# Two layers of attention and mixture-of-experts feed-forward over 32 batches

A Trainium2 kernel in raw Bass, and a series of changes to it. Each change is traced through the code, then its result is given.

Each attention layer first projects eight groups of four batches and splits the fp32 queries and keys into three bf16 parts. The sync engine stacks those parts into a four-slot buffer, and the scalar engine's DMA queue stages each batch from there into a four-deep ring, `q_st` and `k_st`. For each batch the tensor engine computes scores (`p1`), the vector engine takes negated maxima, and these return as three extra query rows so that a second score pass (`p2`) feeds the exponential already shifted. The value matmul carries a column of ones that yields the softmax denominators. Each engine runs its own instruction stream, and inside a layer the ordering between engines and DMAs comes from counted semaphores such as `stacked`, `staged`, `nm_rows` and `exps`.

## The inputs

The reference program's inputs, by name, type and shape:

~~~text
x: float32 [32, 128, 128]
ctx_1024: float32 [32, 128, 128]
L0_xattn_Wq: float32 [128, 128]
L0_xattn_Wk: float32 [128, 128]
L0_xattn_Wv: float32 [128, 128]
L0_xattn_Wo: float32 [128, 128]
L0_ffn_norm_weight: float32 [128]
L0_ffn_router_w: float32 [8, 128]
L0_ffn_sw1: float32 [128, 512]
L0_ffn_sb1: float32 [512]
L0_ffn_sw2: float32 [512, 128]
L0_ffn_sb2: float32 [128]
L0_ffn_ew1: float32 [8, 128, 512]
L0_ffn_eb1: float32 [8, 512]
L0_ffn_ew2: float32 [8, 512, 128]
L0_ffn_eb2: float32 [8, 128]
L1_xattn_w_q: float32 [128, 128]
L1_xattn_w_k: float32 [128, 128]
L1_xattn_w_v: float32 [128, 128]
L1_xattn_w_o: float32 [128, 128]
L1_ffn_Wg: float32 [8, 128]
L1_ffn_ln_scale: float32 [8, 128]
L1_ffn_ln_bias: float32 [8, 128]
L1_ffn_W1: float32 [8, 128, 32]
L1_ffn_b1: float32 [8, 32]
L1_ffn_W2: float32 [8, 32, 128]
L1_ffn_b2: float32 [8, 128]
~~~

## The kernel

This version passes the check below. Parts that the changes do not touch are left out, as marked.

~~~python
from contextlib import ExitStack
import numpy as np
import concourse.bass as bass
from concourse import mybir
P = 128
B = 32
H, D = 16, 8
BLK = 8
GB = 4
G = B // GB
GT = GB * P
E0, HID = 8, 512
NE = E0 + 1
HB = HID // P
E1, H1 = 8, 32
SLOTS = 4
RING = 4
Q_TERMS = (0, 0, 0, 1, 1, 2)
K_TERMS = (0, 1, 2, 0, 1, 0)
TERM_ROWS = 8 * len(Q_TERMS)
SCORE_ROWS = TERM_ROWS + 3
CONSTS = 6
SCALE = float(1.0 / np.sqrt(np.float32(D)))
EPS_LN, EPS_RMS, EPS_TOP = 1e-5, 1e-8, 1e-6
ALU = mybir.AluOpType
ACT = mybir.ActivationFunctionType
F32 = mybir.dt.float32
BF16 = mybir.dt.bfloat16
U32 = mybir.dt.uint32
AX = mybir.AxisListType.X
def wait(eng, sem, value):
    if not (isinstance(value, int) and value <= 0):
        eng.wait_ge(sem, value)
def group_steps(eng, step):
    step(0, 0)
    step(0, 1)
    with eng.Fori(1, G // 2 - 1) as i:
        step(i, 0)
        step(i, 1)
    step(G // 2 - 1, 0)
    step(G // 2 - 1, 1)
def has_group(i, par, ahead):
    return not isinstance(i, int) or 2 * i + par + ahead < G
def batch_steps(eng, step):
    for k in range(RING):
        step(0, k)
    with eng.Fori(1, B // RING - 1) as i:
        for k in range(RING):
            step(i, k)
# ... lines 50 to 53 left out
class Kernel:
# ... lines 55 to 58 left out
    def sb(self, name, shape, dtype=F32):
        return self.ctx.enter_context(self.nc.sbuf_tensor(name, shape, dtype))
    def sem(self, name):
        self.open_sems.append(self.nc.alloc_semaphore(name=name))
        return self.open_sems[-1]
    def renew_semaphores(self):
        self.nc.clear_and_free_semaphores(self.open_sems)
        self.open_sems = []
        self.nc.all_engine_barrier()
    def wait_apart(self, eng, *counts):
        counts = [(sem, value if isinstance(value, int) else eng.to_reg(value)) for sem, value in counts]
        eng.wait_ge(self.const_done, CONSTS)
        for sem, value in counts:
            wait(eng, sem, value)
    def sems(self, prefix, names):
        return {n: self.sem(f"{prefix}_{n}") for n in names.split()}
    def build(self):
        nc = self.nc
        with self.ctx:
# ... lines 78 to 80 left out
            self.big = self.sb("big", [P, 2 * SLOTS * BLK * GT // 2])
            big16 = self.big[:].bitcast(BF16).rearrange("p (w s n) -> p w s n", w=2, s=SLOTS)
            self.stack = [big16[:, w] for w in range(2)]
            self.scratch = self.sb("scratch", [P, RING * 2 * BLK * P // 2])
            sc = self.scratch[:]
            self.c_in = sc[:, 0:2 * GT].rearrange("p (r n) -> p r n", r=2)
            self.cT = sc[:, 2 * GT:4 * GT].rearrange("p (r n) -> p r n", r=2)
            self.xT = sc[:, 4 * GT:6 * GT].rearrange("p (r n) -> p r n", r=2)
            self.xn = sc[:, 6 * GT:7 * GT]
            self.hat = sc[:, 7 * GT:8 * GT]
            st = sc.bitcast(BF16).rearrange("p (r w b t) -> p r w b t", r=RING, w=2, b=BLK)
            self.q_st = [st[:, r, 0] for r in range(RING)]
            self.k_st = [st[:, r, 1] for r in range(RING)]
            self.temp = self.sb("temp", [P, 4, GT])
            self.attn_w = self.sb("attn_w", [P, 6, P])
            self.rope_t = self.sb("rope_t", [P, 2, P])
            self.ident = self.sb("ident", [P, P])
            self.ident16 = self.sb("ident16", [P, P], BF16)
            self.half = self.sb("half", [P, 8])
            self.iota8 = self.sb("iota8", [P, 8])
            self.psum = self.ctx.enter_context(nc.psum_tensor("psum", [P, 8, 512], F32))
            self.consts()
            self.attention(0)
            self.ffn0()
            self.renew_semaphores()
            self.attention(1)
            self.ffn1()
    def consts(self):
        nc = self.nc
        done = self.const_done = nc.alloc_semaphore(name="const_done")
        ii = self.sb("iota_int", [P, 8], mybir.dt.int32)
        with nc.Block() as block:
            @block.gpsimd
            def _(pool):
                nc.gpsimd.memset(self.ident[:], 0.0).then_inc(done, 1)
                pool.wait_ge(done, 1)
                nc.gpsimd.affine_select(out=self.ident[:], in_=self.ident[:], compare_op=ALU.not_equal, fill=1.0,
                                        base=0, pattern=[[-1, P]], channel_multiplier=1).then_inc(done, 1)
                nc.gpsimd.iota(ii[:], pattern=[[1, 8]], base=0, channel_multiplier=0).then_inc(done, 1)
                pool.wait_ge(done, 3)
                nc.gpsimd.tensor_copy(self.ident16[:], self.ident[:]).then_inc(done, 1)
                nc.gpsimd.tensor_copy(self.iota8[:], ii[:]).then_inc(done, 1)
                nc.gpsimd.memset(self.half[:], -0.5).then_inc(done, 1)
    def transpose_in(self, pe, bank, src, **kw):
        for j in range(GB):
            last = self.nc.tensor.transpose(self.psum[:, bank, j * P:(j + 1) * P], src[:, j * P:(j + 1) * P],
                                            self.ident[:])
        return last
    def attention(self, l):
        nc, ps = self.nc, self.psum
        rope = l == 0
        s = self.sems(f"a{l}", """w_in ones_set stats mv veps rstd xn xn_tr c_tr xT cT q_mm qs_mm k_mm ks_mm v_mm
            t1 t2 rot high rest mid low v_out stacked pv_zero p1 negmax split_a split_b split_c split nm_tr nm_out
            p2 exps v_st pv u_out u_tr den y y_tr yT o_mm x_add""")
        x_in = [self.sem(f"a{l}_x_in{r}") for r in range(2)]
        c_in = [self.sem(f"a{l}_c_in{r}") for r in range(2)]
        staged = [self.sem(f"a{l}_staged{r}") for r in range(RING)]
        nm_rows = [self.sem(f"a{l}_nm_rows{r}") for r in range(2)]
        with ExitStack() as local:
            def sb(name, shape, dtype=F32):
                return local.enter_context(nc.sbuf_tensor(f"a{l}_{name}", shape, dtype))
            bn = sb("bn", [P, GB, 6])
            mv = sb("mv", [P, GB, 2])
            veps = sb("veps", [P, GB])
            rstd = sb("rstd", [P, GB])
# ... lines 146 to 159 left out
            XN_BANK, C_BANK, Q_BANK, QS_BANK, K_BANK, KS_BANK, V_BANK = range(7)
# ... lines 161 to 164 left out
            with nc.Block() as block:
                @block.sync
                def _(sp):
                    sp.dma_start(self.attn_w[:], self.ins[f"attn_w{l}"]).then_inc(s["w_in"], 16)
                    if rope:
                        sp.dma_start(self.rope_t[:], self.ins["rope"]).then_inc(s["w_in"], 16)
                    def stack(g, slot, first):
                        sp.wait_ge(s["high"], 2 * g + 2)
                        sp.wait_ge(s["mid"], 2 * g + 2)
                        sp.wait_ge(s["low"], 2 * g + 2)
                        if first:
                            sp.wait_ge(s["ones_set"], g + 1)
                        else:
                            self.wait_apart(sp, *((staged[r], 32 * (g - SLOTS + 1)) for r in range(RING)))
                        wait(sp, s["stacked"], 16 * 24 * g)
                        for w, terms in enumerate((Q_TERMS, K_TERMS)):
                            for par in range(2):
                                for t, part in enumerate(terms):
                                    r0 = 64 * par + 8 * t
                                    sp.dma_start(self.stack[w][r0:r0 + 8, slot],
                                                 self.parts[w][64 * par:64 * par + 64, part, bass.ts(g, GT)],
                                                 ).then_inc(s["stacked"], 16)
                    for g in range(SLOTS):
                        stack(g, g, True)
                    with sp.Fori(SLOTS, G) as g:
                        stack(g, g - SLOTS, False)
                @block.gpsimd
                def _(pool):
                    def ones(g):
                        for w in range(2):
                            last = nc.gpsimd.memset(self.stack[w][:, g].bitcast(F32),
                                                    float(np.array([0x3F803F80], np.uint32).view(np.float32)[0]))
                        last.then_inc(s["ones_set"], 1)
                    def inverse_std(g):
                        self.wait_apart(pool, (s["mv"], g + 1))
                        nc.gpsimd.tensor_scalar(veps[:], mv[:, :, 1], EPS_LN, None, ALU.add).then_inc(s["veps"], 1)
                        pool.wait_ge(s["veps"], g + 1)
                        nc.gpsimd.tensor_tensor(rstd[:], veps[:], self.half[:, 0:GB], ALU.pow).then_inc(s["rstd"], 1)
                    def low(n, w, g):
                        pool.wait_ge(s["mid"], n + 1)
                        nc.gpsimd.tensor_tensor(self.parts[w][:, 2, bass.ts(g, GT)], rest,
                                                self.parts[w][:, 1, bass.ts(g, GT)], ALU.subtract).then_inc(s["low"], 1)
                    ones(0)
                    inverse_std(0)
                    def project(i, par):
                        g = 2 * i + par
                        if has_group(i, par, 1):
                            inverse_std(g + 1)
                        low(2 * g, 0, g)
                        low(2 * g + 1, 1, g)
                    group_steps(pool, project)
                    for g in range(1, SLOTS):
                        ones(g)
                    for r in range(2):
                        last = nc.gpsimd.memset(v_st[:, r, :, D:D + 1], 1.0)
                    last.then_inc(s["v_st"], 1)
                    pool.wait_ge(s["v_out"], G)
                    def step(i, k):
                        b = 4 * i + k
                        p1, p2 = has_batch(i, k, 0), has_batch(i, k, -2)
                        if has_batch(i, k, -1):
                            r = (k - 1) % 2
                            self.wait_apart(pool, (s["nm_out"], b))
                            for par in range(2):
                                pool.dma_start(self.q_st[(k - 1) % RING][64 * par + TERM_ROWS:64 * par + SCORE_ROWS]
                                               .rearrange("p b t -> p (b t)"),
                                               nm_T[24 * par:24 * par + 24, r]).then_inc(nm_rows[r], 16)
                        if p2:
                            self.wait_apart(pool, (s["pv"], 2 * (b - 3)))
                            nc.gpsimd.tensor_copy(v_st[:, k % 2, :, 0:D],
                                                  self.v[:, b - 2].rearrange("p (h d) -> p h d", h=H),
                                                  ).then_inc(s["v_st"], 1)
                        if p1:
                            r = k % 2
                            self.wait_apart(pool, (s["negmax"], 2 * b + 2), (s["nm_tr"], b - 1))
                            nc.gpsimd.tensor_copy(nm_parts[:, r, :, 0], negmax[:, r]).then_inc(s["split_a"], 1)
                            pool.wait_ge(s["split_a"], b + 1)
                            nc.gpsimd.tensor_tensor(nm_rest[:], negmax[:, r], nm_parts[:, r, :, 0],
                                                    ALU.subtract).then_inc(s["split_b"], 1)
                            self.wait_apart(pool, (s["split_b"], b + 1))
                            nc.gpsimd.tensor_copy(nm_parts[:, r, :, 1], nm_rest[:]).then_inc(s["split_c"], 1)
                            pool.wait_ge(s["split_c"], b + 1)
                            nc.gpsimd.tensor_tensor(nm_parts[:, r, :, 2], nm_rest[:], nm_parts[:, r, :, 1],
                                                    ALU.subtract).then_inc(s["split"], 1)
                    batch_steps(pool, step)
                @block.scalar
                def _(act):
# ... lines 252 to 257 left out
                    def inputs(g, par):
# ... lines 259 to 265 left out
                        nc.scalar.activation(self.cT[:, par], ps[:, C_BANK], ACT.Copy).then_inc(s["cT"], 1)
                    def split(n, w, g):
                        src = rot if rope else ps[:, (Q_BANK, K_BANK)[w]]
                        act.wait_ge(s["rot"] if rope else s[("q_mm", "k_mm")[w]], n + 1 if rope else g + 1)
                        nc.scalar.activation(self.parts[w][:, 0, bass.ts(g, GT)], src, ACT.Copy).then_inc(s["high"], 1)
                        act.wait_ge(s["rest"], n + 1)
                        nc.scalar.activation(self.parts[w][:, 1, bass.ts(g, GT)], rest, ACT.Copy).then_inc(s["mid"], 1)
                    load(0, 0)
                    load(1, 1)
                    inputs(0, 0)
                    def project(i, par):
# ... lines 277 to 279 left out
                            load(g + 2, par)
                        if has_group(i, par, 1):
                            inputs(g + 1, 1 - par)
                        split(2 * g, 0, g)
                        split(2 * g + 1, 1, g)
                        act.wait_ge(s["v_mm"], g + 1)
                        nc.scalar.activation(self.v[:, bass.ts(g, GB)], four(ps[:, V_BANK]), ACT.Copy,
                                             ).then_inc(s["v_out"], 1)
                    group_steps(act, project)
                    def stage(i, k):
                        act.wait_ge(s["stacked"], 16 * 24 * (i + 1))
                        slot = i % SLOTS
                        for w, dst in enumerate((self.q_st, self.k_st)):
                            act.dma_start(dst[k], self.stack[w][:, slot].rearrange("p (b j t) -> p j b t", b=BLK,
                                          j=GB)[:, k]).then_inc(staged[k], 16)
                    act.wait_ge(s["v_mm"], G)
                    act.wait_ge(s["low"], 2 * G)
                    stage(0, 0)
                    stage(0, 1)
                    def step(i, k):
                        b = 4 * i + k
                        p1, p2 = has_batch(i, k, 0), has_batch(i, k, -2)
                        if has_batch(i, k, -1):
                            r = (k - 1) % 2
                            act.wait_ge(s["nm_tr"], b)
                            if has_batch(i, k, -3):
                                act.wait_ge(nm_rows[r], 32 * (2 * i + (k - 3) // 2 + 1))
                            nc.scalar.activation(nm_T[:, r], tail16[0:TERM_ROWS, 0:P], ACT.Copy).then_inc(s["nm_out"], 1)
                        def exp(unit):
                            n = 2 * (b - 2) + unit
                            act.wait_ge(s["p2"], n + 1)
                            wait(act, s["pv"], n - 1)
                            nc.scalar.activation(pt[:, unit].rearrange("p a b t -> p (a b t)"),
                                                 ps[:, P2_BANK + 2 * unit:P2_BANK + 2 * unit + 2]
                                                 .rearrange("p a n -> p (a n)"),
                                                 ACT.Exp, scale=SCALE).then_inc(s["exps"], 1)
                        if p2:
                            exp(0)
                        if has_batch(i, k, -3):
                            act.wait_ge(s["y_tr"], b - 2)
                            wait(act, s["o_mm"], b - 3)
                            nc.scalar.activation(yT[:], ps[:, TAIL_BANK, 0:P], ACT.Copy).then_inc(s["yT"], 1)
                        if p2:
                            exp(1)
                        if has_batch(i, k, 2):
                            stage(i + (k + 2) // 4, (k + 2) % 4)
                        if p2:
                            act.wait_ge(s["pv"], 2 * (b - 2) + 2)
                            wait(act, s["u_tr"], b - 2)
                            nc.scalar.activation(u[:], four(ps[:, PV_BANK]), ACT.Copy).then_inc(s["u_out"], 1)
                    batch_steps(act, step)
                @block.vector
                def _(dve):
# ... lines 333 to 349 left out
                    def remainder(n, w, g):
                        mm, mms = (("q_mm", "qs_mm"), ("k_mm", "ks_mm"))[w]
                        banks = ((Q_BANK, QS_BANK), (K_BANK, KS_BANK))[w]
                        if rope:
                            dve.wait_ge(s[mm], g + 1)
                            nc.vector.tensor_tensor(four(t1), four(ps[:, banks[0]]), cos4, ALU.mult).then_inc(s["t1"], 1)
                            dve.wait_ge(s[mms], g + 1)
                            nc.vector.tensor_tensor(four(t2), four(ps[:, banks[1]]), sin4, ALU.mult).then_inc(s["t2"], 1)
                            dve.wait_ge(s["t1"], n + 1)
                            dve.wait_ge(s["t2"], n + 1)
                            wait(dve, s["high"], n)
                            nc.vector.tensor_tensor(rot, t1, t2, ALU.add).then_inc(s["rot"], 1)
                            dve.wait_ge(s["rot"], n + 1)
                        src = rot if rope else ps[:, banks[0]]
                        dve.wait_ge(s["high"], n + 1)
                        wait(dve, s["low"], n)
                        nc.vector.tensor_tensor(rest, src, self.parts[w][:, 0, bass.ts(g, GT)],
                                                ALU.subtract).then_inc(s["rest"], 1)
                    dve.wait_ge(s["w_in"], 32 if rope else 16)
                    norm(0, 0, 1)
                    def project(i, par):
                        g = 2 * i + par
                        if has_group(i, par, 1):
                            norm(g + 1, 1 - par, i + (par + 1) // 2 + 1)
                        remainder(2 * g, 0, g)
                        remainder(2 * g + 1, 1, g)
                    group_steps(dve, project)
                    dve.wait_ge(s["v_out"], G)
                    nc.vector.memset(ps[:, PV_BANK], 0.0).then_inc(s["pv_zero"], 1)
                    def step(i, k):
                        b = 4 * i + k
                        r = k % 2
                        def maxima(unit):
                            dve.wait_ge(s["p1"], 2 * b + unit + 1)
                            if unit == 0:
                                wait(dve, s["split"], b - 1)
                            nc.vector.tensor_reduce(negmax[:, r, :, 4 * unit:4 * unit + 4],
                                                    ps[:, P1_BANK:P1_BANK + 2].rearrange("p a (b t) -> p a b t", b=4),
                                                    AX, ALU.max, negate=True).then_inc(s["negmax"], 1)
                        if has_batch(i, k, 0):
                            maxima(0)
                        if has_batch(i, k, -3):
                            dve.wait_ge(s["u_tr"], b - 2)
                            sums = ps[:, TAIL_BANK].rearrange("p (h n) -> p h n", h=H)
                            nc.vector.reciprocal(rden[:], sums[:, :, D]).then_inc(s["den"], 1)
                            dve.wait_ge(s["den"], b - 2)
                            wait(dve, s["y_tr"], b - 3)
                            nc.vector.tensor_tensor(y[:].rearrange("p (h d) -> p h d", h=H), sums[:, :, 0:D],
                                                    rden[:].unsqueeze(2).to_broadcast([P, H, D]),
                                                    ALU.mult).then_inc(s["y"], 1)
                        if has_batch(i, k, 0):
                            maxima(1)
                        if has_batch(i, k, -3):
                            dve.wait_ge(s["o_mm"], b - 2)
                            nc.vector.tensor_tensor(self.x[:, b - 3], ps[:, TAIL_BANK, P:2 * P], self.x[:, b - 3],
                                                    ALU.add).then_inc(s["x_add"], 1)
                    batch_steps(dve, step)
                @block.tensor
                def _(pe):
                    def transposes(g, par, loads):
# ... lines 410 to 414 left out
                        self.transpose_in(pe, C_BANK, self.c_in[:, par]).then_inc(s["c_tr"], 1)
                    def project_one(bank, weight, rhs, done):
                        nc.tensor.matmul(ps[:, bank], weight, rhs, start=True, stop=True).then_inc(s[done], 1)
                    pe.wait_ge(s["w_in"], 32 if rope else 16)
                    transposes(0, 0, 1)
                    def project(i, par):
                        g = 2 * i + par
                        pe.wait_ge(s["xT"], g + 1)
                        wait(pe, s["rest"], 2 * g)
                        project_one(Q_BANK, w_q, self.xT[:, par], "q_mm")
                        if rope:
                            project_one(QS_BANK, w_qs, self.xT[:, par], "qs_mm")
                        if has_group(i, par, 1):
                            transposes(g + 1, 1 - par, i + (par + 1) // 2 + 1)
                        pe.wait_ge(s["cT"], g + 1)
                        project_one(K_BANK, w_k, self.cT[:, par], "k_mm")
                        if rope:
                            project_one(KS_BANK, w_ks, self.cT[:, par], "ks_mm")
                        wait(pe, s["v_out"], g)
                        for j in range(GB):
                            last = nc.tensor.matmul(ps[:, V_BANK, j * P:(j + 1) * P], self.cT[:, par, j * P:(j + 1) * P],
                                                    w_v, start=True, stop=True)
                        last.then_inc(s["v_mm"], 1)
                    group_steps(pe, project)
                    pe.wait_ge(s["rest"], 2 * G)
                    pe.wait_ge(s["pv_zero"], 1)
                    def step(i, k):
                        b = 4 * i + k
                        r2 = (k - 2) % RING
                        def scores(bank, unit, stat, mov, rows):
                            for j in range(4):
                                for par in range(2):
                                    r0, blk = 64 * par, 4 * unit + j
                                    last = nc.tensor.matmul(ps[:, bank + par, j * P:(j + 1) * P],
                                                            stat[r0:r0 + rows, blk], mov[r0:r0 + rows, blk],
                                                            start=True, stop=True)
                            return last
                        def p1(unit):
                            if unit == 0:
                                pe.wait_ge(staged[k], 32 * (i + 1))
                            wait(pe, s["negmax"], 2 * b + unit)
                            scores(P1_BANK, unit, self.q_st[k], self.k_st[k], TERM_ROWS).then_inc(s["p1"], 1)
                        def p2(unit):
                            if unit == 0:
                                pe.wait_ge(nm_rows[k % 2], 32 * (2 * i + (k - 2) // 2 + 1))
                            wait(pe, s["exps"], 2 * (b - 3) + unit + 1)
                            scores(P2_BANK + 2 * unit, unit, self.k_st[r2], self.q_st[r2], SCORE_ROWS
                                   ).then_inc(s["p2"], 1)
                        def pv(unit):
                            n = 2 * (b - 2) + unit
                            if unit == 0:
                                pe.wait_ge(s["v_st"], b)
                                wait(pe, s["u_out"], b - 2)
                            pe.wait_ge(s["exps"], n + 1)
                            for par in range(2):
                                for j in range(4):
                                    last = nc.tensor.matmul(ps[32 * j:32 * j + D + 1, PV_BANK,
                                                               (2 * par + unit) * P:(2 * par + unit + 1) * P],
                                                            v_st[:, k % 2, 8 * par + 4 * unit + j],
                                                            pt[:, unit, par, j], start=True, stop=True,
# ... lines 475 to 478 left out
                        if has_batch(i, k, -1):
                            self.wait_apart(pe, (s["split"], b), (s["x_add"], b - 3))
                            nc.tensor.transpose(tail16[0:TERM_ROWS, 0:P],
                                                nm_parts[:, (k - 1) % 2].rearrange("p a n b -> p (a n b)"),
                                                self.ident16[:]).then_inc(s["nm_tr"], 1)
                        if has_batch(i, k, -2):
                            p2(0)
                        if has_batch(i, k, -3):
                            pe.wait_ge(s["u_out"], b - 2)
                            if has_batch(i, k, -1):
                                pe.wait_ge(s["nm_out"], b)
                            wait(pe, s["x_add"], b - 3)
                            for n in range(4):
# ... lines 492 to 509 left out
    def ffn0(self):
# ... lines 511 to 513 left out
        UP_BANK, DOWN_BANK, T_BANK, MISC_BANK = 0, 4, 6, 7
# ... lines 515 to 517 left out
        with ExitStack() as local:
            def sb(name, shape, dtype=F32):
                return local.enter_context(nc.sbuf_tensor(f"f0_{name}", shape, dtype))
# ... lines 521 to 548 left out
            with nc.Block() as block:
                @block.sync
                def _(sp):
                    for dst, name in ((b1, "f0_b1"), (b2, "f0_b2"), (rw, "f0_rw"), (nw, "f0_nw")):
                        sp.dma_start(dst[:], self.ins[name]).then_inc(s["small_in"], 16)
                    sp.dma_start(w1, self.ins["f0_w1"]).then_inc(s["w1_in"], 16)
                    sp.dma_start(w2, self.ins["f0_w2"]).then_inc(s["w2_in"], 16)
                @block.gpsimd
                def _(pool):
                    def roots(g):
                        self.wait_apart(pool, (s["mv"], g + 1))
                        nc.gpsimd.tensor_scalar(veps[:], mv[:, :, 1], EPS_LN, None, ALU.add).then_inc(s["veps"], 1)
                        pool.wait_ge(s["veps"], g + 1)
                        nc.gpsimd.tensor_tensor(rstd[:], veps[:], self.half[:, 0:GB], ALU.pow).then_inc(s["rstd"], 1)
                        self.wait_apart(pool, (s["sq"], g + 1))
                        nc.gpsimd.tensor_scalar(sveps[:], sq[:], 1.0 / P, EPS_RMS, ALU.mult, ALU.add,
                                                ).then_inc(s["sveps"], 1)
                        pool.wait_ge(s["sveps"], g + 1)
                        nc.gpsimd.tensor_tensor(srstd[:], sveps[:], self.half[:, 0:GB], ALU.pow,
                                                ).then_inc(s["srstd"], 1)
                    with pool.Fori(0, G) as g:
                        roots(g)
                @block.scalar
                def _(act):
# ... lines 573 to 598 left out
                    def step(i, par):
                        g = 2 * i + par
                        for e in range(NE):
                            n = NE * g + e
                            for hb in range(HB):
                                act.wait_ge(s["up"], HB * n + hb + 1)
                                if hb == 0:
                                    wait(act, s["down"], n - 1)
                                nc.scalar.activation(hid[:, (par + e) % 2, hb], ps[:, UP_BANK + hb], ACT.Relu,
                                                     bias=b1[:, HB * e + hb:HB * e + hb + 1]).then_inc(s["relu"], 1)
                            if has_group(i, par, 1):
                                if e == 1:
                                    squares(g + 1)
                                if e == 4:
                                    copy_xT(g + 1, 1 - par)
                                if e == 6:
                                    probs(g + 1)
                                if e == 8:
                                    copy_combT(g + 1, 1 - par)
                    group_steps(act, step)
                @block.vector
                def _(dve):
                    def norm1(g):
                        for j in range(GB):
                            last = nc.vector.bn_stats(bn[:, j], self.x[:, 4 * g + j])
                        last.then_inc(s["stats"], 1)
                        self.wait_apart(dve, (s["stats"], g + 1), (s["rstd"], g))
                        for j in range(GB):
                            last = nc.vector.bn_aggr(mv[:, j], bn[:, j])
                        last.then_inc(s["mv"], 1)
                        dve.wait_ge(s["mv"], g + 1)
                        dve.wait_ge(s["rstd"], g + 1)
# ... lines 631 to 692 left out
                    def step(i, par):
                        g = 2 * i + par
                        for e in range(NE):
                            if has_group(i, par, 1):
                                if e == 0:
                                    norm1(g + 1)
                                if e == 2:
                                    norm2(g + 1)
                                if e == 7:
                                    route(g + 1, 1 - par)
                            wait(dve, s["acc"], NE * g + e)
                            accumulate(NE * g + e, g, par, e)
                    group_steps(dve, step)
                @block.tensor
                def _(pe):
# ... lines 708 to 725 left out
                    def up(n, par, e):
                        for hb in range(HB):
                            wait(pe, s["relu"], HB * (n - 1) + hb + 1)
                            nc.tensor.matmul(ps[:, UP_BANK + hb], w1[:, e, hb * P:(hb + 1) * P], xT[:, par],
                                             start=True, stop=True).then_inc(s["up"], 1)
                    def down(n, par, e, combT_ready=None):
                        wait(pe, s["acc"], n - 1)
# ... lines 733 to 750 left out
                    def step(i, par):
                        g = 2 * i + par
                        for e in range(NE):
                            n = NE * g + e
                            up(n, par, e)
                            if has_group(i, par, 1):
                                if e == 4:
                                    transposes(g + 1)
                                if e == 6:
                                    logits(g + 1, 1 - par)
                                if e == 8:
                                    comb_transpose(g + 1, 1 - par)
                            if e > 0:
                                down(n - 1, par, e - 1)
                        down(NE * g + NE - 1, par, E0, g + 1)
                    group_steps(pe, step)
    def ffn1(self):
        nc, ps = self.nc, self.psum
        s = self.sems("f1", """w_in w_folded fold_mm bias expand stats mv veps rstd xt xstats xmv xveps xrstd xh
            xt_tr xh_tr xtT xhT logit_mm logit top8 idx idxf mask mask_tr maskT mask16 up gelu spread hm down out
            out_dma""")
        XT_BANK, XH_BANK, UP_BANK, SPREAD_BANK, DOWN_BANK, MISC_BANK = 0, 1, 2, 4, 6, 7
        NB1 = E1 * H1 // P
        xt, xh = self.xn, self.hat
        xtT, xhT = self.xT, self.cT
        with ExitStack() as local:
            def sb(name, shape, dtype=F32):
                return local.enter_context(nc.sbuf_tensor(f"f1_{name}", shape, dtype))
# ... lines 779 to 804 left out
            with nc.Block() as block:
                @block.sync
                def _(sp):
                    pairs = ((w1, "f1_w1"), (lns, "f1_lns"), (lnb, "f1_lnb"), (b1, "f1_b1"), (w2, "f1_w2"),
                             (b2, "f1_b2"), (wg, "f1_wg"), (expand, "f1_expand"))
                    for dst, name in pairs:
                        sp.dma_start(dst[:], self.ins[name]).then_inc(s["w_in"], 16)
                    with sp.Fori(0, G) as g:
                        sp.wait_ge(s["out"], g + 1)
                        sp.dma_start(self.out[:, bass.ts(g, GB)], self.x[:, bass.ts(g, GB)]).then_inc(s["out_dma"], 16)
                    sp.wait_ge(s["out_dma"], 16 * G)
                @block.gpsimd
                def _(pool):
                    def inverse_std(g, which, ready, add, done):
                        self.wait_apart(pool, (s[ready], g + 1))
                        nc.gpsimd.tensor_scalar(veps[:, which], mv[:, which, :, 1], EPS_LN, None, ALU.add,
                                                ).then_inc(s[add], 1)
                        pool.wait_ge(s[add], g + 1)
                        nc.gpsimd.tensor_tensor(rstd[:, which], veps[:, which], self.half[:, 0:GB], ALU.pow,
                                                ).then_inc(s[done], 1)
                    with pool.Fori(0, G) as g:
                        inverse_std(g, 0, "mv", "veps", "rstd")
                        inverse_std(g, 1, "xmv", "xveps", "xrstd")
                @block.scalar
                def _(act):
                    def inputs(g):
                        act.wait_ge(s["xt_tr"], g + 1)
                        wait(act, s["logit_mm"], g)
                        nc.scalar.activation(xtT[:, 0], ps[:, XT_BANK], ACT.Copy).then_inc(s["xtT"], 1)
                        act.wait_ge(s["xh_tr"], g + 1)
                        wait(act, s["up"], 2 * g)
                        nc.scalar.activation(xhT[:, 0], ps[:, XH_BANK], ACT.Copy).then_inc(s["xhT"], 1)
                    def gelu(g, par):
                        wait(act, s["hm"], 2 * (g - 1))
                        for blk in range(NB1):
                            act.wait_ge(s["up"], 2 * g + blk + 1)
                            nc.scalar.activation(hg[:, par, blk], ps[:, UP_BANK + blk], ACT.Gelu,
                                                 bias=b1e[:, blk:blk + 1]).then_inc(s["gelu"], 1)
                    def masks(g):
                        act.wait_ge(s["mask_tr"], g + 1)
                        wait(act, s["down"], g)
                        nc.scalar.activation(maskT[:], ps[0:E1, MISC_BANK], ACT.Copy).then_inc(s["maskT"], 1)
                        wait(act, s["spread"], g)
                        nc.scalar.activation(mask16[:], ps[0:E1, MISC_BANK], ACT.Copy).then_inc(s["mask16"], 1)
                    act.wait_ge(s["w_in"], 16 * 8)
                    nc.scalar.activation(expand16[:], expand[:], ACT.Copy).then_inc(s["expand"], 1)
                    inputs(0)
                    act.wait_ge(s["bias"], 1)
                    gelu(0, 0)
                    def step(i, par):
                        g = 2 * i + par
                        if has_group(i, par, 1):
                            inputs(g + 1)
                        masks(g)
                        if has_group(i, par, 1):
                            gelu(g + 1, 1 - par)
                    group_steps(act, step)
                @block.vector
                def _(dve):
                    def norm(g, which, src, dst, stats, mvs, ready, read, done):
                        for j in range(GB):
                            last = nc.vector.bn_stats(bn[:, which, j], src[j])
# ... lines 867 to 874 left out
                        for j in range(GB):
                            last = nc.vector.tensor_scalar(cols(dst, j), src[j], mv[:, which, j, 0:1],
                                                           rstd[:, which, j:j + 1], ALU.subtract, ALU.mult)
                        last.then_inc(s[done], 1)
                    def norms(g):
                        norm(g, 0, [self.x[:, 4 * g + j] for j in range(GB)], xt, "stats", "mv", "rstd", "xt_tr", "xt")
# ... lines 881 to 909 left out
                    def step(i, par):
                        g = 2 * i + par
                        dve.wait_ge(s["spread"], g + 1)
                        wait(dve, s["down"], g)
                        for blk in range(NB1):
                            dve.wait_ge(s["gelu"], 2 * g + blk + 1)
                            nc.vector.tensor_tensor(hm[:, blk], hg[:, par, blk], ps[:, SPREAD_BANK + blk],
                                                    ALU.mult).then_inc(s["hm"], 1)
                        if has_group(i, par, 1):
                            route(g + 1)
                        dve.wait_ge(s["down"], g + 1)
                        nc.vector.tensor_tensor(self.x[:, bass.ts(g, GB)],
                                                ps[:, DOWN_BANK].rearrange("p (j n) -> p j n", j=GB),
                                                self.x[:, bass.ts(g, GB)], ALU.add).then_inc(s["out"], 1)
                        if has_group(i, par, 2):
                            norms(g + 2)
# ... lines 926 to 961 left out
                    def step(i, par):
                        g = 2 * i + par
                        if has_group(i, par, 1):
                            transposes(g + 1)
                        pe.wait_ge(s["mask"], g + 1)
                        for j in range(GB):
                            last = nc.tensor.transpose(ps[0:E1, MISC_BANK, j * P:(j + 1) * P], mask[:, j],
                                                       self.ident[:])
                        last.then_inc(s["mask_tr"], 1)
                        pe.wait_ge(s["mask16"], g + 1)
                        wait(pe, s["hm"], 2 * g)
                        for blk in range(NB1):
                            last = nc.tensor.matmul(ps[:, SPREAD_BANK + blk], expand16[:, blk * P:(blk + 1) * P],
                                                    mask16[:], start=True, stop=True)
                        last.then_inc(s["spread"], 1)
                        if has_group(i, par, 1):
                            logits(g + 1)
                            up(g + 1)
                        pe.wait_ge(s["hm"], 2 * g + 2)
                        wait(pe, s["out"], g)
                        for j in range(GB):
                            out = ps[:, DOWN_BANK, j * P:(j + 1) * P]
                            nc.tensor.matmul(out, cols(maskT, j), b2[:], start=True, stop=False)
                            for blk in range(NB1):
                                last = nc.tensor.matmul(out, cols(hm[:, blk], j), w2[:, blk], start=False,
                                                        stop=(blk == NB1 - 1))
                        last.then_inc(s["down"], 1)
# ... lines 989 to 1000 left out
def kernel(**inputs):
# ... lines 1002 to 1033 left out
    ins = {n: nc.dram_tensor(f"in_{n}", v.shape, mybir.dt.from_np(v.dtype), kind="ExternalInput").ap()
           for n, v in arrays.items()}
    out = nc.dram_tensor("out", (P, B, P), F32, kind="ExternalOutput").ap()
# ... lines 1037 to 1040 left out
~~~

## The check

Each version is built for the chip and then run in the instruction-level simulator with its race detector on. The run must end, and the outputs must be finite and agree with the reference within bounds. A version can fail by a data race (a PSUM bank conflict among them), a semaphore race, a deadlock, NaN or inf, wrong values, a read of memory that it has not written, or a refusal by the build. The simulator fills memory that was never written with NaN and refuses most reads of bytes that still belong to an earlier tile.

## Change 1, to the kernel above

~~~diff
--- before.py
+++ after.py
@@ -19,7 +19,7 @@
 K_TERMS = (0, 1, 2, 0, 1, 0)
 TERM_ROWS = 8 * len(Q_TERMS)
 SCORE_ROWS = TERM_ROWS + 3
-CONSTS = 6
+CONSTS = 7
 SCALE = float(1.0 / np.sqrt(np.float32(D)))
 EPS_LN, EPS_RMS, EPS_TOP = 1e-5, 1e-8, 1e-6
 ALU = mybir.AluOpType
@@ -90,7 +90,8 @@
             self.hat = sc[:, 7 * GT:8 * GT]
             st = sc.bitcast(BF16).rearrange("p (r w b t) -> p r w b t", r=RING, w=2, b=BLK)
             self.q_st = [st[:, r, 0] for r in range(RING)]
-            self.k_st = [st[:, r, 1] for r in range(RING)]
+            self.k_high = self.sb("k_high", [P, RING, BLK, P], BF16)
+            self.k_st = [(st[:, r, 1], self.k_high[:, r]) for r in range(RING)]
             self.temp = self.sb("temp", [P, 4, GT])
             self.attn_w = self.sb("attn_w", [P, 6, P])
             self.rope_t = self.sb("rope_t", [P, 2, P])
@@ -121,6 +122,8 @@
                 nc.gpsimd.tensor_copy(self.ident16[:], self.ident[:]).then_inc(done, 1)
                 nc.gpsimd.tensor_copy(self.iota8[:], ii[:]).then_inc(done, 1)
                 nc.gpsimd.memset(self.half[:], -0.5).then_inc(done, 1)
+                nc.gpsimd.memset(self.k_high[0:64].rearrange("p r b t -> p (r b t)").bitcast(F32), 0.0,
+                                 ).then_inc(done, 1)
     def transpose_in(self, pe, bank, src, **kw):
         for j in range(GB):
             last = self.nc.tensor.transpose(self.psum[:, bank, j * P:(j + 1) * P], src[:, j * P:(j + 1) * P],
@@ -130,7 +133,7 @@
         nc, ps = self.nc, self.psum
         rope = l == 0
         s = self.sems(f"a{l}", """w_in ones_set stats mv veps rstd xn xn_tr c_tr xT cT q_mm qs_mm k_mm ks_mm v_mm
-            t1 t2 rot high rest mid low v_out stacked pv_zero p1 negmax split_a split_b split_c split nm_tr nm_out
+            t1 t2 rot high rest mid low v_out stacked zeroed p1 negmax split_a split_b split_c split nm_tr nm_out
             p2 exps v_st pv u_out u_tr den y y_tr yT o_mm x_add""")
         x_in = [self.sem(f"a{l}_x_in{r}") for r in range(2)]
         c_in = [self.sem(f"a{l}_c_in{r}") for r in range(2)]
@@ -191,9 +194,9 @@
                 @block.gpsimd
                 def _(pool):
                     def ones(g):
-                        for w in range(2):
-                            last = nc.gpsimd.memset(self.stack[w][:, g].bitcast(F32),
-                                                    float(np.array([0x3F803F80], np.uint32).view(np.float32)[0]))
+                        two_ones = float(np.array([0x3F803F80], np.uint32).view(np.float32)[0])
+                        for w, value in enumerate((0.0, two_ones)):
+                            last = nc.gpsimd.memset(self.stack[w][:, g].bitcast(F32), value)
                         last.then_inc(s["ones_set"], 1)
                     def inverse_std(g):
                         self.wait_apart(pool, (s["mv"], g + 1))
@@ -289,9 +292,12 @@
                     def stage(i, k):
                         act.wait_ge(s["stacked"], 16 * 24 * (i + 1))
                         slot = i % SLOTS
-                        for w, dst in enumerate((self.q_st, self.k_st)):
-                            act.dma_start(dst[k], self.stack[w][:, slot].rearrange("p (b j t) -> p j b t", b=BLK,
-                                          j=GB)[:, k]).then_inc(staged[k], 16)
+                        q, kk = (self.stack[w][:, slot].rearrange("p (b j t) -> p j b t", b=BLK, j=GB)[:, k]
+                                 for w in range(2))
+                        act.dma_start(self.q_st[k], q).then_inc(staged[k], 16)
+                        for par in range(2):
+                            act.dma_start(self.k_st[k][par][64 * par:64 * par + 64], kk[64 * par:64 * par + 64],
+                                          ).then_inc(staged[k], 16)
                     act.wait_ge(s["v_mm"], G)
                     act.wait_ge(s["low"], 2 * G)
                     stage(0, 0)
@@ -375,7 +381,10 @@
                         remainder(2 * g + 1, 1, g)
                     group_steps(dve, project)
                     dve.wait_ge(s["v_out"], G)
-                    nc.vector.memset(ps[:, PV_BANK], 0.0).then_inc(s["pv_zero"], 1)
+                    nc.vector.memset(ps[:, PV_BANK], 0.0).then_inc(s["zeroed"], 1)
+                    for r in range(RING):
+                        last = nc.vector.memset(self.k_st[r][0][64:P].bitcast(F32), 0.0)
+                    last.then_inc(s["zeroed"], 1)
                     def step(i, k):
                         b = 4 * i + k
                         r = k % 2
@@ -437,29 +446,27 @@
                         last.then_inc(s["v_mm"], 1)
                     group_steps(pe, project)
                     pe.wait_ge(s["rest"], 2 * G)
-                    pe.wait_ge(s["pv_zero"], 1)
+                    pe.wait_ge(s["zeroed"], 2)
                     def step(i, k):
                         b = 4 * i + k
                         r2 = (k - 2) % RING
-                        def scores(bank, unit, stat, mov, rows):
-                            for j in range(4):
-                                for par in range(2):
-                                    r0, blk = 64 * par, 4 * unit + j
+                        def scores(bank, unit, stat, mov):
+                            for par in range(2):
+                                for j in range(4):
                                     last = nc.tensor.matmul(ps[:, bank + par, j * P:(j + 1) * P],
-                                                            stat[r0:r0 + rows, blk], mov[r0:r0 + rows, blk],
+                                                            stat[par][:, 4 * unit + j], mov[par][:, 4 * unit + j],
                                                             start=True, stop=True)
                             return last
                         def p1(unit):
                             if unit == 0:
-                                pe.wait_ge(staged[k], 32 * (i + 1))
+                                pe.wait_ge(staged[k], 48 * (i + 1))
                             wait(pe, s["negmax"], 2 * b + unit)
-                            scores(P1_BANK, unit, self.q_st[k], self.k_st[k], TERM_ROWS).then_inc(s["p1"], 1)
+                            scores(P1_BANK, unit, [self.q_st[k]] * 2, self.k_st[k]).then_inc(s["p1"], 1)
                         def p2(unit):
                             if unit == 0:
                                 pe.wait_ge(nm_rows[k % 2], 32 * (2 * i + (k - 2) // 2 + 1))
                             wait(pe, s["exps"], 2 * (b - 3) + unit + 1)
-                            scores(P2_BANK + 2 * unit, unit, self.k_st[r2], self.q_st[r2], SCORE_ROWS
-                                   ).then_inc(s["p2"], 1)
+                            scores(P2_BANK + 2 * unit, unit, self.k_st[r2], [self.q_st[r2]] * 2).then_inc(s["p2"], 1)
                         def pv(unit):
                             n = 2 * (b - 2) + unit
                             if unit == 0:
~~~

The change runs the score matmuls over all 128 rows, with `k_st` split into two zero-padded buffers, zeros in the query pad rows, and three staging DMAs per batch instead of two. Two things are to be checked: whether the `staged` counts that `stack` awaits cover every DMA still reading the slot, and whether the zero halves of `k_st` are written before `p1` reads them.

`stage` now issues three DMAs per batch, each with `.then_inc(staged[k], 16)`: the query block and two 64-row key halves. A batch therefore adds 48, and `p1` waits for `48 * (i + 1)`. `stack` still waits for `32 * (g - SLOTS + 1)`. Its first refill has `g = 4`, so the first `staged` wait asks `staged[0]` for 32 of the 48 that group 0 brings. Any two of the three DMAs can supply that; the Trainium skill's DMA page says that completion is not FIFO per issuing engine. The wait on `staged[3]` has the same shortfall, and no wait between it and that refill's DMAs covers that batch's third DMA, so the refill can overwrite slot 0 while it is being read.

The memset of `k_high[0:64]` is the seventh `const_done` increment. Pool waits for `CONSTS` in `inverse_std(0)`, before any `low`, and stacking and staging follow `low`. The other zero half is the second `zeroed` increment, which the tensor engine awaits before `step`. This place holds; the `staged` wait does not.

Verdict: it fails with a semaphore race.

Result: the version failed with a semaphore race.

~~~text
SemaphoreRace: SP (I-214) waits for semaphore $151 a0_staged0 >= 32, which can be met by Activation (I-1058) (incremented it to 16), Activation (I-1059) (incremented it to 32) and also by Activation (I-1058) (incremented it to 16), Activation (I-1059) (incremented it to 32), Activation (I-1060) (incremented it to 48), Activation (I-1082) (incremented it to 64), Activation (I-1083) (incremented it to 80), Activation (I-1084) (incremented it to 96), Activation (I-1275) (incremented it to 144): on hardware the wait may pass after either.
~~~

## Change 2, to the kernel above

~~~diff
--- before.py
+++ after.py
@@ -191,9 +191,9 @@
                 @block.gpsimd
                 def _(pool):
                     def ones(g):
-                        for w in range(2):
-                            last = nc.gpsimd.memset(self.stack[w][:, g].bitcast(F32),
-                                                    float(np.array([0x3F803F80], np.uint32).view(np.float32)[0]))
+                        two_ones = float(np.array([0x3F803F80], np.uint32).view(np.float32)[0])
+                        for w, value in enumerate((0.0, two_ones)):
+                            last = nc.gpsimd.memset(self.stack[w][:, g].bitcast(F32), value)
                         last.then_inc(s["ones_set"], 1)
                     def inverse_std(g):
                         self.wait_apart(pool, (s["mv"], g + 1))
~~~

The change makes `ones` fill the query half of `stack` with zeros, while the key half keeps its bf16 ones. Two things are to be checked: whether rows `TERM_ROWS` to `SCORE_ROWS` of `q_st` receive the `nm_T` values before `p2` reads them, and whether `p1` gives the same maxima whatever the query pad rows hold.

`q_st` is staged from `stack[0]`, so rows 48 to 63 of each 64-row half arrive as zeros, while the matching key rows still arrive as ones. Pool then issues two DMAs from `nm_T` into rows 48 to 50 of the two halves, each adding 16 to `nm_rows[r]`. A batch numbered m uses `nm_rows[m % 2]` and brings it to 32 * (m // 2 + 1). `p2` at step `b` handles batch `b - 2` and waits for `32 * (2 * i + (k - 2) // 2 + 1)`, the same number. Those DMAs also follow staging: they wait on `nm_out`, which follows `nm_tr`, `split`, `negmax` and the batch's own `p1`, and `p1` waited for `staged[k]`.

`p1` passes `TERM_ROWS`, which is 48, so `scores` reads `stat[r0:r0 + rows, blk]` over exactly the six 8-row terms. The pad rows take no part in the maxima. `p2` reads `SCORE_ROWS`, 51 rows, whose last three have been replaced by then. No matmul reads a filler value from the query half.

Verdict: it passes the check.

Result: the version passed the check.

## Change 3, on top of change 2

~~~diff
--- before.py
+++ after.py
@@ -19,7 +19,7 @@
 K_TERMS = (0, 1, 2, 0, 1, 0)
 TERM_ROWS = 8 * len(Q_TERMS)
 SCORE_ROWS = TERM_ROWS + 3
-CONSTS = 6
+CONSTS = 7
 SCALE = float(1.0 / np.sqrt(np.float32(D)))
 EPS_LN, EPS_RMS, EPS_TOP = 1e-5, 1e-8, 1e-6
 ALU = mybir.AluOpType
@@ -90,7 +90,8 @@
             self.hat = sc[:, 7 * GT:8 * GT]
             st = sc.bitcast(BF16).rearrange("p (r w b t) -> p r w b t", r=RING, w=2, b=BLK)
             self.q_st = [st[:, r, 0] for r in range(RING)]
-            self.k_st = [st[:, r, 1] for r in range(RING)]
+            self.k_high = self.sb("k_high", [P, RING, BLK, P], BF16)
+            self.k_st = [(st[:, r, 1], self.k_high[:, r]) for r in range(RING)]
             self.temp = self.sb("temp", [P, 4, GT])
             self.attn_w = self.sb("attn_w", [P, 6, P])
             self.rope_t = self.sb("rope_t", [P, 2, P])
@@ -121,6 +122,8 @@
                 nc.gpsimd.tensor_copy(self.ident16[:], self.ident[:]).then_inc(done, 1)
                 nc.gpsimd.tensor_copy(self.iota8[:], ii[:]).then_inc(done, 1)
                 nc.gpsimd.memset(self.half[:], -0.5).then_inc(done, 1)
+                nc.gpsimd.memset(self.k_high[0:64].rearrange("p r b t -> p (r b t)").bitcast(F32), 0.0,
+                                 ).then_inc(done, 1)
     def transpose_in(self, pe, bank, src, **kw):
         for j in range(GB):
             last = self.nc.tensor.transpose(self.psum[:, bank, j * P:(j + 1) * P], src[:, j * P:(j + 1) * P],
@@ -130,7 +133,7 @@
         nc, ps = self.nc, self.psum
         rope = l == 0
         s = self.sems(f"a{l}", """w_in ones_set stats mv veps rstd xn xn_tr c_tr xT cT q_mm qs_mm k_mm ks_mm v_mm
-            t1 t2 rot high rest mid low v_out stacked pv_zero p1 negmax split_a split_b split_c split nm_tr nm_out
+            t1 t2 rot high rest mid low v_out stacked zeroed p1 negmax split_a split_b split_c split nm_tr nm_out
             p2 exps v_st pv u_out u_tr den y y_tr yT o_mm x_add""")
         x_in = [self.sem(f"a{l}_x_in{r}") for r in range(2)]
         c_in = [self.sem(f"a{l}_c_in{r}") for r in range(2)]
@@ -175,7 +178,7 @@
                         if first:
                             sp.wait_ge(s["ones_set"], g + 1)
                         else:
-                            self.wait_apart(sp, *((staged[r], 32 * (g - SLOTS + 1)) for r in range(RING)))
+                            self.wait_apart(sp, *((staged[r], 48 * (g - SLOTS + 1)) for r in range(RING)))
                         wait(sp, s["stacked"], 16 * 24 * g)
                         for w, terms in enumerate((Q_TERMS, K_TERMS)):
                             for par in range(2):
@@ -289,9 +292,12 @@
                     def stage(i, k):
                         act.wait_ge(s["stacked"], 16 * 24 * (i + 1))
                         slot = i % SLOTS
-                        for w, dst in enumerate((self.q_st, self.k_st)):
-                            act.dma_start(dst[k], self.stack[w][:, slot].rearrange("p (b j t) -> p j b t", b=BLK,
-                                          j=GB)[:, k]).then_inc(staged[k], 16)
+                        q, kk = (self.stack[w][:, slot].rearrange("p (b j t) -> p j b t", b=BLK, j=GB)[:, k]
+                                 for w in range(2))
+                        act.dma_start(self.q_st[k], q).then_inc(staged[k], 16)
+                        for par in range(2):
+                            act.dma_start(self.k_st[k][par][64 * par:64 * par + 64], kk[64 * par:64 * par + 64],
+                                          ).then_inc(staged[k], 16)
                     act.wait_ge(s["v_mm"], G)
                     act.wait_ge(s["low"], 2 * G)
                     stage(0, 0)
@@ -375,7 +381,10 @@
                         remainder(2 * g + 1, 1, g)
                     group_steps(dve, project)
                     dve.wait_ge(s["v_out"], G)
-                    nc.vector.memset(ps[:, PV_BANK], 0.0).then_inc(s["pv_zero"], 1)
+                    nc.vector.memset(ps[:, PV_BANK], 0.0).then_inc(s["zeroed"], 1)
+                    for r in range(RING):
+                        last = nc.vector.memset(self.k_st[r][0][64:P].bitcast(F32), 0.0)
+                    last.then_inc(s["zeroed"], 1)
                     def step(i, k):
                         b = 4 * i + k
                         r = k % 2
@@ -437,29 +446,27 @@
                         last.then_inc(s["v_mm"], 1)
                     group_steps(pe, project)
                     pe.wait_ge(s["rest"], 2 * G)
-                    pe.wait_ge(s["pv_zero"], 1)
+                    pe.wait_ge(s["zeroed"], 2)
                     def step(i, k):
                         b = 4 * i + k
                         r2 = (k - 2) % RING
-                        def scores(bank, unit, stat, mov, rows):
-                            for j in range(4):
-                                for par in range(2):
-                                    r0, blk = 64 * par, 4 * unit + j
+                        def scores(bank, unit, stat, mov):
+                            for par in range(2):
+                                for j in range(4):
                                     last = nc.tensor.matmul(ps[:, bank + par, j * P:(j + 1) * P],
-                                                            stat[r0:r0 + rows, blk], mov[r0:r0 + rows, blk],
+                                                            stat[par][:, 4 * unit + j], mov[par][:, 4 * unit + j],
                                                             start=True, stop=True)
                             return last
                         def p1(unit):
                             if unit == 0:
-                                pe.wait_ge(staged[k], 32 * (i + 1))
+                                pe.wait_ge(staged[k], 48 * (i + 1))
                             wait(pe, s["negmax"], 2 * b + unit)
-                            scores(P1_BANK, unit, self.q_st[k], self.k_st[k], TERM_ROWS).then_inc(s["p1"], 1)
+                            scores(P1_BANK, unit, [self.q_st[k]] * 2, self.k_st[k]).then_inc(s["p1"], 1)
                         def p2(unit):
                             if unit == 0:
                                 pe.wait_ge(nm_rows[k % 2], 32 * (2 * i + (k - 2) // 2 + 1))
                             wait(pe, s["exps"], 2 * (b - 3) + unit + 1)
-                            scores(P2_BANK + 2 * unit, unit, self.k_st[r2], self.q_st[r2], SCORE_ROWS
-                                   ).then_inc(s["p2"], 1)
+                            scores(P2_BANK + 2 * unit, unit, self.k_st[r2], [self.q_st[r2]] * 2).then_inc(s["p2"], 1)
                         def pv(unit):
                             n = 2 * (b - 2) + unit
                             if unit == 0:
~~~

The change runs the score matmuls over all 128 rows against two zero-padded `k_st` buffers, stages three DMAs per batch, and raises the `staged` thresholds to multiples of 48. Two things are to be checked: whether the memset of `k_st[r][0][64:P]` follows every earlier use of those `scratch` bytes, and whether each `staged` wait covers all three DMAs of its batch.

`k_st[r][0]` overlays `c_in[:, 1]`, `cT[:, 1]`, `xT[:, 1]` and `hat` in `scratch`. The tensor engine reads the projection buffers in its transposes and in the Q, K and V matmuls, and the eighth `v_mm` sits on the last of these. The Trainium skill's TensorE page says that matmuls complete in program order, so all those reads precede it. The scalar engine's eighth `v_out` follows that, and the vector engine waits for `v_out` of 8 before its memsets. Staging writes rows 0 to 63 of these buffers and the memsets rows 64 to 127, and the tensor engine waits for `zeroed` of 2. The printed attention code does not use `hat`. `k_high[0:64]` is zeroed before `const_done` reaches `CONSTS`, which Pool awaits before any `low`, so before any staging. The query pad rows arrive as zeros, so the taller `p1` adds nothing to the scores.

Three DMAs add 48 per batch. `p1` waits for `48 * (i + 1)`, and `stack` for 48, 96, 144 and 192 at `g` 4 to 7, which is all that groups 0 to `g - 4` add. The next group's staging at a ring position comes after `exp(1)` of the batch there. That needs `p2`, then `nm_rows`, then the maxima of a `p1` that saw the full count, so the counts cannot mix.

Verdict: it passes the check.

Result: the version passed the check.

## Change 4, on top of change 3

~~~diff
--- before.py
+++ after.py
@@ -194,9 +194,9 @@
                 @block.gpsimd
                 def _(pool):
                     def ones(g):
-                        two_ones = float(np.array([0x3F803F80], np.uint32).view(np.float32)[0])
-                        for w, value in enumerate((0.0, two_ones)):
-                            last = nc.gpsimd.memset(self.stack[w][:, g].bitcast(F32), value)
+                        for w in range(2):
+                            last = nc.gpsimd.memset(self.stack[w][:, g].bitcast(F32),
+                                                    float(np.array([0x3F803F80], np.uint32).view(np.float32)[0]))
                         last.then_inc(s["ones_set"], 1)
                     def inverse_std(g):
                         self.wait_apart(pool, (s["mv"], g + 1))
~~~

The change makes `ones` fill the query half of `stack` with bf16 ones instead of zeros, as the key half already is, with the full-height score matmuls kept. Two things are to be checked: whether the pad-row products in `p1` and `p2` leave the normalised `y` within bounds, and whether the zero halves of `k_st` cancel every row of the other parity.

`stack` overwrites 48 rows per half, so rows 48 to 63 of both the query and key stacks stay at one. In `p1` these 16 pairs add 16 to every score, and the maximum rises by the same 16. Its negated value is split into three parts that replace query rows 48 to 50. In `p2` those rows contribute minus the maximum minus 16, and the 13 pairs left in rows 51 to 63 add 13. Every score of a query is thus its distance from the maximum, less 3. With `SCALE` near 0.354 each exponential carries one common factor, about 0.35. The column `v_st[:, r, :, D:D + 1]` of ones puts the same factor into the denominator, so `rden` removes it from `y`.

Rows 64 to 127 of `k_st[r][0]` and rows 0 to 63 of `k_high` are set to zero, and `stage` writes only `64 * par:64 * par + 64`. The query rows opposite hold finite terms, ones or maximum parts; `p2` waits for both `nm_rows` DMAs. Each such product is zero, whether the filler is one or zero.

Verdict: it passes the check.

Result: the version passed the check.

## Change 5, to the kernel above

~~~diff
--- before.py
+++ after.py
@@ -175,7 +175,7 @@
                         if first:
                             sp.wait_ge(s["ones_set"], g + 1)
                         else:
-                            self.wait_apart(sp, *((staged[r], 32 * (g - SLOTS + 1)) for r in range(RING)))
+                            self.wait_apart(sp, *((staged[r], 48 * (g - SLOTS + 1)) for r in range(RING)))
                         wait(sp, s["stacked"], 16 * 24 * g)
                         for w, terms in enumerate((Q_TERMS, K_TERMS)):
                             for par in range(2):
~~~

The change raises the `staged` threshold that `stack` awaits before refilling a slot from 32 to 48 per group, while `stage` still issues two DMAs per batch. Two things are to be checked: whether each threshold can be reached by staging that needs no later `stack` call, and whether reaching it means that both DMAs reading the slot have finished for every `r`.

`stage` issues two DMAs per batch, each adding 16, so every group adds 32 to each `staged[r]`. The refill waits become 48, 96, 144 and 192 for `g` 4 to 7. They need staging up to groups 1, 2, 4 and 5. Groups 1 and 2 lie in the first four stacks, and `stack` has already issued groups 4 and 5 when `g` is 6 and 7. Each threshold can be reached, so no circle forms.

At `g = 4` the first of the `staged` waits is on `staged[0]`. Group 0 supplies 32, and the missing 16 must come from `stage(1, 0)`, whose query and key DMAs are issued back to back on the same semaphore with no wait between them. Either may finish first, so 48 falls inside that pair and identifies neither DMA: the wait is a semaphore race. A chip would not lose data here, because `stage(1, 0)` follows `exp(1)` of batch 0, hence a `p1` that had seen 32, so both of batch 0's reads of slot 0 are over. The check still refuses a count that either of two DMAs can complete.

Verdict: it fails with a semaphore race.

Result: the version failed with a semaphore race.

~~~text
SemaphoreRace: SP (I-213) waits for semaphore $151 a0_staged0 >= 48, which can be met by Activation (I-1057) (incremented it to 16), Activation (I-1058) (incremented it to 32), Activation (I-1077) (incremented it to 48) and also by Activation (I-1057) (incremented it to 16), Activation (I-1058) (incremented it to 32), Activation (I-1077) (incremented it to 48), Activation (I-1078) (incremented it to 64), Activation (I-1247) (incremented it to 96): on hardware the wait may pass after either.
~~~
